# A change to a kernel

A Trainium2 kernel in raw Bass. Each change is traced through the code before it is run; then its result is given, and at the end why.

## The kernel

This version passes the check below. Parts that the changes do not touch are left out, as marked.

~~~python
import concourse.bass as bass
from concourse import mybir
from contextlib import ExitStack
def build(nc, x, src, dst, etype, ew, w0, bias0, gate_w, gate_b, w1, w3, w2, bases, w_comp, bias1, wf, out):
    fp32, bf16, i32, u32 = mybir.dt.float32, mybir.dt.bfloat16, mybir.dt.int32, mybir.dt.uint32
    f32r = mybir.dt.float32r
    ALU = mybir.AluOpType
    ACT = mybir.ActivationFunctionType
    AX = mybir.AxisListType.X
    P = 128
    N, D = x.shape
    T = N // P
    K = D // P
    EDGES = src.shape[0]
    EC = EDGES // P
    E, _, M = w1.shape
    MC = M // P
    R, B = w_comp.shape
    NBIN = wf.shape[0]
# ... lines 20 to 24 left out
    NRING = 4
    PR = 4
    ROUNDS = E // 2 // PR
    EDGE_ROUND = 1
    U = K * D
    NP = E // 2
    NOVMAX = 32
    NEG, TAKEN = -1.0e30, -3.0e30
    CELLS = N * N
    ROWS = CELLS + P
    table = nc.dram_tensor("cell_table", [ROWS, B], fp32, kind="Internal").ap()
    ctx = ExitStack()
    with ctx:
        def sb(name, shape, dt=fp32):
            return ctx.enter_context(nc.sbuf_tensor(name, shape, dt))
        def sem(name):
            return ctx.enter_context(nc.semaphore(name))
        raw = sb("raw", [P, NRING, U])
        raw2 = sb("raw2", [P, NRING, M * D // P])
        whi = sb("whi", [P, 2, U + M * D // P], f32r)
        wlo = sb("wlo", [P, 2, U + M * D // P], f32r)
        fr = sb("split_arena", [P, 6144], f32r)
        extra = sb("extra", [P, EDGES])
        areg = sb("areg", [P, EDGES])
# ... lines 49 to 52 left out
        ident = sb("ident", [P, P])
        before = sb("before", [P, P])
        onesb = sb("onesb", [P, 1], bf16)
        ones = sb("ones", [P, P])
        iota_n = sb("iota_n", [P, N], bf16)
        iota_w = sb("iota_w", [P, W])
        identb = sb("identb", [P, P], bf16)
# ... lines 60 to 81 left out
        csum_now = sb("csum_now", [P, B])
# ... lines 83 to 105 left out
        oincl = sb("oincl", [P, E])
        ov_e = sb("ov_e", [P, 1])
        ov_m = sb("ov_m", [P, 1])
        ov_k = sb("ov_k", [P, NOVMAX])
# ... lines 110 to 116 stand in the diff
        D1 = oneh[:, NH * N:2 * NH * N].rearrange("p (c n) -> p c n", n=N)
        eqb = extra[:, EDGES // 2:EDGES].bitcast(bf16).rearrange("p (c q) -> p c q", q=P)
        rel_v = raw[:, 1:4, :].rearrange("p a b -> p (a b)")[0:R, 0:EDGES]
        rel_i = rel_v.bitcast(i32)
        relh = rel_v.bitcast(bf16)[:, 0:EDGES]
        relh_c = relh.rearrange("r (p c) -> r c p", c=EC)
        keyrow = areg[:, :].rearrange("p (c q) -> p c q", q=P)
        eq = extra[:, 0:EDGES // 2].bitcast(bf16).rearrange("p (c q) -> p c q", q=P)
        atab = areg[:, 0:T * N * B].rearrange("p (t d b) -> p t d b", t=T, b=B)
        zero = pa[:, 0:ROWS * B // P // 8]
# ... lines 127 to 140 left out
        coef3 = pa[:, 1280:1280 + 3 * EC * B // 2].bitcast(bf16).rearrange("p (c i b) -> p c i b", c=EC, i=3)
# ... lines 142 to 147 left out
        yw = pa[:, 2560:3072]
        xg = fr[:, 0:2048].rearrange("p (u k q s) -> p u k q s", u=2, k=K, q=4)
        hiT = fr[:, 3072:3840].rearrange("p (h m s) -> p h m s", h=2, m=MC)
        PT = fr[:, 3840:4352].rearrange("p (u t s) -> p u t s", u=2, t=T)
# ... lines 152 to 157 stand in the diff
        ps = ctx.enter_context(nc.psum_tensor("ps", [P, 8, 512], fp32))
        s_x, s_w0, s_edges, s_ew, s_wc, s_rel = (sem(n) for n in (
            "x_loaded", "w0_loaded", "edges_loaded", "ew_loaded", "wcomp_loaded", "relations_loaded"))
        s_gate, s_gateb, s_b0, s_b1 = (sem(n) for n in ("gate_loaded", "gateb_loaded", "bias0_loaded", "bias1_loaded"))
        s_unit = [sem(f"unit{i}_loaded") for i in range(NRING)]
        s_two = [sem(f"w2_{i}_loaded") for i in range(NRING)]
        s_zeroset, s_zeroed, s_cellsum, s_scat, s_atab = (sem(n) for n in (
            "zero_set", "table_zeroed", "cell_sums_made", "scattered", "table_loaded"))
        s_const, s_dve, s_pool = sem("constants_made"), sem("dve_chain"), sem("pool_chain")
        s_key, s_onehot, s_keyrow, s_keyrow_sb, s_eq, s_relh = (sem(n) for n in (
            "key_made", "onehots_made", "keyrow_done", "keyrow_copied", "equalities_made", "relation_onehot_made"))
        s_coefps, s_coef, s_csps = sem("coef_product"), sem("coef_made"), sem("cellsum_product")
        s_adj, s_T0, s_T0sb, s_o0, s_h1, s_hT, s_hTsb = (sem(n) for n in (
            "adj_made", "adj_h_product", "adj_h_copied", "gcn_product", "h1_made", "hT_done", "hT_copied"))
        s_gT, s_gTsb, s_logit, s_score, s_sel, s_rank, s_route, s_ovtab = (sem(n) for n in (
            "gateT_done", "gateT_copied", "logits_done", "scores_made", "selected", "ranks_done", "routed", "overflow_listed"))
        s_P, s_xgp, s_xgh, s_xgl, s_PTp, s_PT = (sem(n) for n in (
            "onehot_made", "gather_done", "gathered_hi", "gathered_lo", "PT_product", "PT_copied"))
        s_uhi, s_ulo, s_uused, s_2hi, s_2lo, s_used = (sem(n) for n in (
            "unit_hi", "unit_lo", "units_used", "w2_hi", "w2_lo", "experts_used"))
        s_sg, s_hid, s_T, s_Th, s_Tl, s_gsp, s_gs = (sem(n) for n in (
            "silu_made", "hidden_made", "hidden_transposed", "hiddenT_hi", "hiddenT_lo", "slot_weight_product", "slot_weight"))
        s_yh, s_yl, s_comb, s_padded, s_h1st, s_rest, s_hb, s_ovd = (sem(n) for n in (
# ... lines 181 to 187 stand in the diff
        o_w, o_P, o_xgp, o_xg, o_gs, o_PT, o_up, o_silu, o_hh, o_T, o_Tc, o_down, o_y, o_done = (
            sem("over_" + n) for n in ("loaded", "onehot", "gather", "xg_copied", "slot_weight", "PT_copied", "up",
                                       "silu", "hidden", "transposed", "hiddenT_copied", "down", "y_copied", "done"))
        s_h2, s_zp, s_zhi, s_zlo, s_h3, s_h3T, s_h3Tsb = (sem(n) for n in (
            "h2_made", "ah_product", "ah_hi", "ah_lo", "h3_made",
            "h3T_done", "h3T_copied"))
        s_mb, s_hm, s_mrow, s_fin, s_out = (sem(n) for n in (
# ... lines 195 to 197 left out
        def _(sp):
            sp.dma_start(xcur[:, :, :], x.rearrange("(t p) d -> p t d", p=P)).then_inc(s_x, 16)
            sp.dma_start(w0_sb, w0.rearrange("(p k) o -> p k o", k=K)).then_inc(s_w0, 16)
            def load_unit(slot, e):
                one = bass.ds(e, 1)
                sp.dma_start(raw[:, slot, 0:U // 2], w1[one].rearrange("a (p k) m -> p (a k m)", k=K)).then_inc(s_unit[slot], 16)
                sp.dma_start(raw[:, slot, U // 2:U], w3[one].rearrange("a (p k) m -> p (a k m)", k=K)).then_inc(s_unit[slot], 16)
            def load_two(slot, e):
                sp.dma_start(raw2[:, slot, :], w2[bass.ds(e, 1)].rearrange("a (p k) m -> p (a k m)", k=MC)).then_inc(s_two[slot], 16)
            def load_units(q, slot, free=None):
                for i in range(2):
                    if free is not None:
                        sp.wait_ge(s_ulo, 2 * free + 2 * i + 2)
                    load_unit(slot + i, 2 * q + i)
            def load_twos(q, slot, free=None):
                for i in range(2):
                    if free is not None:
                        sp.wait_ge(s_2lo, free + i + 1)
                    load_two(slot + i, 2 * q + i)
# ... lines 217 to 240 left out
            for b in range(B + NBIN):
                e = E + b
                of = bases[b] if b < B else wf[b - B]
                sp.wait_ge(s_ulo, 2 * (e - NRING) + 2)
                for half in range(2):
                    cols = slice(half * U // 2, (half + 1) * U // 2)
                    sp.dma_start(raw[:, e % NRING, cols],
                                 of.rearrange("(p k) o -> p (k o)", k=K)[:, cols]).then_inc(s_unit[e % NRING], 16)
# ... lines 249 to 253 left out
        def _(pool):
            gp = nc.gpsimd
            chain = [0]
            def link(ins):
                chain[0] += 1
                ins.then_inc(s_pool, 1)
                pool.wait_ge(s_pool, chain[0])
# ... lines 261 to 274 left out
            gp.tensor_copy(identb[:, :], ident[:, :]).then_inc(s_const, 1)
            gp.memset(zero, 0.0).then_inc(s_zeroset, 1)
            gp.memset(fr[:, 0:3840].bitcast(fp32), 0.0).then_inc(s_padded, 1)
# ... lines 278 to 283 left out
            gp.tensor_tensor(h_r, h[:, :, :], hb[:, 0], ALU.subtract).then_inc(s_rest, 1)
            pool.wait_ge(s_h1st, 2)
            gp.tensor_tensor(h_r, h_r, hb[:, 1], ALU.subtract).then_inc(s_rest, 1)
# ... lines 287 to 292 left out
            gp.tensor_tensor(eqb, eq, before[:, :].unsqueeze(1).to_broadcast([P, EC, P]),
                             ALU.mult).then_inc(s_eq, 1)
            def two_lo(e, b, slot):
                pool.wait_ge(s_2hi, e + 1)
                gp.tensor_tensor(wlo[:, b, U:], raw2[:, slot, :], whi[:, b, U:].bitcast(fp32), ALU.subtract).then_inc(s_2lo, 1)
            for e in range(4, 8):
                two_lo(e, e % 2, e % NRING)
# ... lines 300 to 302 left out
            link(gp.tensor_scalar(idxf[:, :], key[:, :], spare[:, 0:1], None, ALU.subtract))
            link(gp.tensor_tensor(idxf[:, :], idxf[:, :], isdup[:, :], ALU.mult))
            link(gp.tensor_tensor(idxf[:, :], key[:, :], idxf[:, :], ALU.subtract))
            link(gp.tensor_copy(idx[:, :], idxf[:, :]))
            def scatter(c, one):
                if not (isinstance(c, int) and c == 0):
                    pool.wait_ge(s_scat, 16 * c)
                gp.tensor_copy(idx_now[:, :], idx[:, one])
                gp.tensor_copy(csum_now[:, :], csum[:, one, :].rearrange("p c b -> p (c b)")).then_inc(s_now, 1)
                pool.wait_ge(s_now, c + 1)
# ... lines 313 to 339 stand in the diff
                if b >= 2:
                    pool.wait_ge(s_uused, E + B + b - 1)
                gp.tensor_tensor(zz[:, b % 2, 1], hT3[:, 1].bitcast(fp32),
                                 mrow[:, b, :].unsqueeze(1).to_broadcast([P, K, N]), ALU.mult).then_inc(s_hml, 1)
        @block.scalar
        def _(act):
            sc = nc.scalar
# ... lines 347 to 357 left out
            sc.activation(den[:, 0:1], ones[:, 0:1], ACT.Sigmoid)
            act.wait_ge(s_T0, 1)
            sc.copy(hT[:, :, :], ps[:, 6:8, :].rearrange("p a (k n) -> p (a k) n", k=2)).then_inc(s_T0sb, 1)
            act.wait_ge(s_gT, 1)
            sc.copy(gT[:, :, :], ps[:, 4, 0:K * E].rearrange("p (k e) -> p k e", k=K)).then_inc(s_gTsb, 1)
            for t in range(T):
                act.wait_ge(s_y0, t + 1)
                sc.copy(y0[:, t, :], ps[:, t, :]).then_inc(s_y0sb, 1)
            act.wait_ge(s_zeroset, 1)
            tz = table.rearrange("(p r) b -> p (r b)", p=P)
            q = ROWS * B // P // 8
            for i in range(8):
                act.dma_start(tz[:, i * q:(i + 1) * q], zero).then_inc(s_zeroed, 16)
            for e in range(2):
                act.wait_ge(s_unit[e], 32)
                for half in range(2):
                    c = slice(half * U // 2, (half + 1) * U // 2)
                    sc.copy(whi[:, e, c], raw[:, e, c]).then_inc(s_uhi, 1)
            for g in range((EC + 3) // 4):
                n = min(4, EC - 4 * g)
                act.wait_ge(s_keyrow, g + 1)
                sc.copy(areg[:, g * 512:g * 512 + n * P], ps[:, g % 2, 0:n * P]).then_inc(s_keyrow_sb, 1)
            act.wait_ge(s_h1, 1)
            sc.copy(hb[:, 0], h[:, :, :]).then_inc(s_h1st, 1)
            act.wait_ge(s_hT, 1)
            sc.copy(hT[:, 0:2, :], ps[:, 2, :].rearrange("p (k n) -> p k n", k=2)).then_inc(s_hTsb, 1)
# ... lines 384 to 387 left out
            sc.copy(hb[:, 1], h_r).then_inc(s_h1st, 1)
            act.wait_ge(s_rest, 2)
            sc.copy(hb[:, 2], h_r).then_inc(s_hb, 1)
            def early(p, n):
                return isinstance(p, int) and p < n
            def times(e, slot):
                return e // NRING + 1 if isinstance(e, int) else (e - slot) // NRING + 1
            def unit_hi(e, b, slot, fill, half):
                if half == 0:
                    act.wait_ge(s_unit[slot], 32 * (fill + 1))
                    if not early(e, 2):
                        act.wait_ge(s_uused, e - 1)
                c = slice(half * U // 2, (half + 1) * U // 2)
                sc.copy(whi[:, b, c], raw[:, slot, c]).then_inc(s_uhi, 1)
            def two_hi(e, b, slot, fill):
                act.wait_ge(s_two[slot], 16 * (fill + 1))
                if not early(e, 2):
                    act.wait_ge(s_used, e - 1)
                sc.copy(whi[:, b, U:], raw2[:, slot, :]).then_inc(s_2hi, 1)
            def gathered_hi(p, u):
                act.wait_ge(s_xgp, p + 1)
                sc.copy(xg[:, u, :, 0::3, :], ps[:, 0, :].rearrange("p (k i s) -> p k i s", k=K, i=2)).then_inc(s_xgh, 1)
            def y_hi(p):
                act.wait_ge(s_used, 2 * p + 2)
                sc.copy(yy[:, 0, :], ps[:, 4, :]).then_inc(s_yh, 1)
            def pair(p, j, r, last=False):
                u = j % 2
                at, nxt = 2 * u, 2 * (1 - u)
                fill = r * (PR // 2) + j // 2
                nfill = fill + u
                def cross(i):
# ... lines 419 to 433 stand in the diff
                act.wait_ge(s_T, p + 1)
                sc.copy(own_slots(hiT[:, 0]), ps[:, 1, 0:MC * P].rearrange("p (m i s) -> p m i s", m=MC, i=2)).then_inc(s_Th, 1)
                act.wait_ge(s_PTp, p + 1)
                sc.copy(PT[:, u], ps[:, 5, 0:T * P].rearrange("p (t s) -> p t s", t=T)).then_inc(s_PT, 1)
                two_hi(2 * p + 1, 1, at + 1, fill)
# ... lines 439 to 451 stand in the diff
            with act.If(nov > 0):
                with act.Fori(0, nov) as v:
                    act.wait_ge(o_xgp, v + 1)
                    sc.copy(xw, ps[:, 0, 0:K * W].rearrange("p (k s) -> p k s", k=K)).then_inc(o_xg, 1)
                    sc.copy(PTw[0:W, :], ps[0:W, 5, 0:T * P]).then_inc(o_PT, 1)
                    act.wait_ge(o_up, v + 1)
                    sc.activation(sg[0:W, :], ps[0:W, 2, 0:M], ACT.Silu).then_inc(o_silu, 1)
# ... lines 459 to 468 stand in the diff
                    act.wait_ge(s_uused, E + b - 1)
                sc.copy(zz[:, b % 2, 0], ps[:, 2 * (b % 2):2 * (b % 2) + 2, :].rearrange("p a (k n) -> p (a k) n", k=2)).then_inc(s_zhi, 1)
            links_hi(0)
# ... lines 472 to 477 stand in the diff
            for g in range(NBIN // 2):
                act.wait_ge(s_mrow, 2 * g + 2)
                sc.copy(mrow[:, 2 * g:2 * g + 2, :], ps[:, g, :].rearrange("p (b n) -> p b n", b=2)).then_inc(s_mrow_sb, 1)
            for b in range(B, B + NBIN):
                split_next(b)
        @block.vector
        def _(dve):
            v_ = nc.vector
            chain = [0]
            def link(ins):
                chain[0] += 1
                ins.then_inc(s_dve, 1)
                dve.wait_ge(s_dve, chain[0])
            def unit_lo(e, b, slot, half):
                c = slice(half * U // 2, (half + 1) * U // 2)
                dve.wait_ge(s_uhi, 2 * e + half + 1)
                v_.tensor_tensor(wlo[:, b, c], raw[:, slot, c], whi[:, b, c].bitcast(fp32), ALU.subtract).then_inc(s_ulo, 1)
            def rsqrt(out_, in_, add):
                link(v_.tensor_scalar(nw_v[:, :], in_, add, None, ALU.add))
                link(v_.tensor_scalar(nw_i[:, :], nw_v[:, :].bitcast(i32), 1, None, ALU.logical_shift_right))
                link(v_.tensor_scalar(out_.bitcast(i32), nw_i[:, :], -1.0, float(0x5F3759DF), ALU.mult, ALU.add))
                for _ in range(3):
                    link(v_.scalar_tensor_tensor(out=nw_t[:, :], in0=out_, scalar=-0.5, in1=nw_v[:, :],
                                                 op0=ALU.mult, op1=ALU.mult))
                    link(v_.tensor_tensor(nw_t[:, :], nw_t[:, :], out_, ALU.mult))
                    link(v_.scalar_tensor_tensor(out=out_, in0=nw_t[:, :], scalar=1.5, in1=out_,
                                                 op0=ALU.add, op1=ALU.mult))
# ... lines 505 to 519 left out
            v_.scalar_tensor_tensor(out=key[:, :], in0=srcf[:, :], scalar=float(N), in1=dstf[:, :],
                                    op0=ALU.mult, op1=ALU.add).then_inc(s_key, 1)
# ... lines 522 to 541 left out
            v_.tensor_copy(links[:, :, :], ps[:, 2:4, 0:N]).then_inc(s_lk, 1)
# ... lines 543 to 554 left out
            for t in range(T):
                v_.tensor_scalar(y0[:, t, :], y0[:, t, :], dinv[:, t:t + 1], None, ALU.mult).then_inc(s_y0d, 1)
# ... lines 557 to 572 left out
            v_.tensor_tensor(coef[:, :, :], ps[:, 5, 0:EC * B].rearrange("p (c b) -> p c b", b=B),
                             ew_sb[:, :].unsqueeze(2).to_broadcast([P, EC, B]), ALU.mult).then_inc(s_coef, 1)
# ... lines 575 to 603 left out
            link(v_.tensor_tensor(gw[:, :, :], scores[:, :, :], sel[:, :, :], ALU.mult))
            link(v_.tensor_reduce(den[:, :], gw[:, :, :], AX, ALU.add))
            link(v_.reciprocal(den[:, :], den[:, :]))
            for t in range(T):
                link(v_.tensor_scalar(gw[:, t, :], gw[:, t, :], den[:, t:t + 1], SCALE, ALU.mult, ALU.mult))
            dve.wait_ge(s_rank, 1)
            link(v_.scalar_tensor_tensor(out=rankm[:, :, :], in0=ps[:, 5, 0:T * E].rearrange("p (t e) -> p t e", t=T),
                                         scalar=1.0, in1=sel[:, :, :], op0=ALU.add, op1=ALU.mult))
            link(v_.tensor_scalar(rankm[:, :, :], rankm[:, :, :], -1.0, None, ALU.add))
            def early(p, n):
                return isinstance(p, int) and p < n
            iota_b = iota_w[:, :].unsqueeze(1).to_broadcast([P, 2, W])
            def make_onehots(p, u):
                if not early(p, 2):
                    dve.wait_ge(s_PTp, p - 1)
                for t in range(T):
                    ranks = rankm[:, t, bass.ds(2 * p, 2)].unsqueeze(2).to_broadcast([P, 2, W])
# ... lines 621 to 625 left out
            unit_lo(1, 1, 1, 1)
            link(v_.tensor_copy(gwb[:, :, :, 0], gw[:, :, :]))
            link(v_.tensor_tensor(gw_r[:, :, :], gw[:, :, :], gwb[:, :, :, 0], ALU.subtract))
            link(v_.tensor_copy(gwb[:, :, :, 1], gw_r[:, :, :]))
# ... lines 630 to 638 stand in the diff
                                 xg[:, u, :, 0::3, :].bitcast(fp32), ALU.subtract).then_inc(s_xgl, 1)
            def slot_weights(p):
                dve.wait_ge(s_gsp, p + 1)
                for i in range(2):
# ... lines 643 to 645 left out
            def y_lo(p):
                dve.wait_ge(s_yh, p + 1)
                v_.tensor_tensor(yy[:, 1, :], ps[:, 4, :], yy[:, 0, :].bitcast(fp32), ALU.subtract).then_inc(s_yl, 1)
            def pair(p, j, last=False, twos=False):
                u = j % 2
                at, nxt = 2 * u, 2 * (1 - u)
                def add_parts(i):
                    dve.wait_ge(s_cross, 2 * p + i + 1)
# ... lines 654 to 661 stand in the diff
                v_.scalar_tensor_tensor(out=hid, in0=act13[:, M:2 * M], scalar=gs[:, 0:1], in1=sg,
# ... lines 663 to 685 stand in the diff
                        make_onehots(p + 2, j % 2)
            def list_windows():
                dve.wait_ge(s_sel, 2)
                link(v_.tensor_scalar(ovc[:, :], cnt[:, :], float(W), None, ALU.is_gt))
                for q in range(2, N // W):
                    link(v_.scalar_tensor_tensor(out=ovc[:, :], in0=cnt[:, :], scalar=float(W * q), in1=ovc[:, :],
                                                 op0=ALU.is_gt, op1=ALU.add))
                link(v_.tensor_tensor_scan(out=oincl[:, :], data0=ones[:, 0:E], data1=ovc[:, :], initial=0.0,
                                           op0=ALU.mult, op1=ALU.add))
                link(v_.tensor_scalar(osel[:, :], oincl[:, :], pidx[:, 0:1], None, ALU.is_le))
                link(v_.tensor_reduce(ov_e[:, :], osel[:, :], AX, ALU.add))
                link(v_.tensor_tensor(osel[:, :], osel[:, :], ovc[:, :], ALU.mult))
                link(v_.tensor_reduce(ov_m[:, :], osel[:, :], AX, ALU.add))
                link(v_.tensor_tensor(ov_m[:, :], pidx[:, :], ov_m[:, :], ALU.subtract))
                link(v_.tensor_scalar(ov_m[:, :], ov_m[:, :], 1.0, float(W), ALU.add, ALU.mult))
                v_.tensor_scalar(ov_d[:, 0:NOVMAX], ident[:, 0:NOVMAX], ov_e[:, 0:1], None, ALU.mult)
                v_.tensor_scalar(ov_d[:, NOVMAX:], ident[:, 0:NOVMAX], ov_m[:, 0:1], None, ALU.mult).then_inc(s_ovd, 1)
                dve.wait_ge(s_coef, 1)
                link(v_.tensor_copy(coef3[:, :, 0, :], coef[:, :, :]))
                link(v_.tensor_tensor(coef[:, :, :], coef[:, :, :], coef3[:, :, 0, :], ALU.subtract))
                link(v_.tensor_copy(coef3[:, :, 1, :], coef[:, :, :]))
                link(v_.tensor_tensor(coef[:, :, :], coef[:, :, :], coef3[:, :, 1, :], ALU.subtract))
# ... lines 708 to 712 left out
            v_.tensor_copy(dup[:, :], ps[:, 5, EC * B:EC * (B + 1)])
            v_.tensor_copy(csum[:, :, :], ps[:, 5, 0:EC * B].rearrange("p (c b) -> p c b", b=B)).then_inc(s_cellsum, 1)
            o = EC * (B + 1)
            v_.tensor_copy(ov_i[:, 0:NOVMAX], ps[:, 5, o:o + NOVMAX])
            v_.tensor_copy(ov_k[:, :], ps[:, 5, o + NOVMAX:o + 2 * NOVMAX]).then_inc(o_done, 1)
            v_.tensor_copy(ov_i[:, NOVMAX:NOVMAX + 1], oincl[:, E - 1:E]).then_inc(s_ovtab, 1)
# ... lines 719 to 725 stand in the diff
            with dve.If(nov > 0):
                with dve.Fori(0, nov) as v:
                    e = dve.value_load(ov_i[0:1, bass.ds(v, 1)], min_val=0, max_val=E - 1)
                    for t in range(T):
                        last = v_.scalar_tensor_tensor(
                            out=Pb[:, 0, t, 0:W], in0=rankm[:, t, bass.ds(e, 1)].to_broadcast([P, W]),
                            scalar=ov_k[:, bass.ds(v, 1)], in1=iota_w[:, :], op0=ALU.subtract, op1=ALU.is_equal)
# ... lines 733 to 737 left out
                    v_.scalar_tensor_tensor(out=hid[0:W, :], in0=ps[0:W, 2, M:2 * M], scalar=gs[0:W, 0:1], in1=sg[0:W, :],
                                            op0=ALU.mult, op1=ALU.mult).then_inc(o_hh, 1)
# ... lines 740 to 742 left out
            dve.wait_ge(s_comb, NP)
            for t in range(T):
                link(v_.tensor_tensor(xcur[:, t, :], xcur[:, t, :], ps[:, 6 + t, :], ALU.add))
            norm_stats()
            for t in range(T):
# ... lines 748 to 760 stand in the diff
                                 zz[:, b % 2, 0].bitcast(fp32), ALU.subtract).then_inc(s_zlo, 1)
            links_lo(0)
# ... lines 763 to 771 stand in the diff
                last = v_.tensor_scalar(h[:, t, :], xcur[:, t, :], mv[:, t, 0:1], rstd[:, t:t + 1],
                                        ALU.subtract, ALU.mult)
            last.then_inc(s_h3, 1)
            dve.wait_ge(s_h3, 1)
            link(v_.memset(above[:, :, 0:1], 1.0))
# ... lines 777 to 788 stand in the diff
                             hT3[:, 0].bitcast(fp32), ALU.subtract).then_inc(s_h3Tsb, 1)
            dve.wait_ge(s_h3Tsb, 2)
            def masked(b, eng, ns, part, done):
                eng.wait_ge(s_mrow_sb, b // 2 + 1)
                if b >= 2:
                    eng.wait_ge(s_uused, E + B + b - 1)
# ... lines 795 to 806 stand in the diff
            mm = nc.tensor.matmul
            tr = nc.tensor.transpose
            def transpose_h(bank, done):
                for k in range(K):
                    for t in range(T):
                        o = (k % 2) * N + t * P
                        last = tr(ps[:, bank + k // 2, o:o + P], h[:, t, k::K], ident[:, :])
                last.then_inc(done, 1)
# ... lines 815 to 817 left out
            def count(c):
                pe.wait_ge(s_onehot, c + 1)
                for t in range(T):
                    last = mm(ps[:, 2 + t, 0:N], S1[:, c % NH, t * P:(t + 1) * P], D1[:, c % NH, :],
# ... lines 822 to 827 left out
            for t in range(T):
                for k in range(K):
                    last = mm(ps[:, t, :], hT[:, k, t * P:(t + 1) * P], w0_sb[:, k, :],
# ... lines 831 to 833 left out
            for k in range(K):
                last = tr(ps[:, 4, k * E:(k + 1) * E], gate_sb[:, k::K], ident[0:E, 0:E])
# ... lines 836 to 860 left out
            for t in range(T):
                for st in range(T):
                    pe.wait_ge(s_y0d, st + 1)
# ... lines 864 to 882 left out
            mm(ps[:, 5, 2 * E:3 * E], ones[:, :], sel[:, 0, :], start=True, stop=False)
            mm(ps[:, 5, 2 * E:3 * E], ones[:, :], sel[:, 1, :], start=False, stop=True).then_inc(s_rank, 1)
            def split_product(out_, pairs, n, start=True, stop=True):
                for k in range(n):
                    (xh, xl), (wh, wl) = pairs(k)
                    mm(out_, xh, wh, start=start and k == 0, stop=False, skip_group_check=True)
                    mm(out_, xh, wl, start=False, stop=False, skip_group_check=True)
                    last = mm(out_, xl, wh, start=False, stop=stop and k == n - 1, skip_group_check=True)
                return last
            def gather(p, u):
                pe.wait_ge(s_P, p + 1)
                for k in range(K):
                    for i in range(3):
                        for t in range(T):
                            last = mm(ps[:, 0, k * P:(k + 1) * P], hb[:, i, t, k::K], Pb[:, u, t, :],
                                      start=i == 0 and t == 0, stop=i == 2 and t == T - 1)
                last.then_inc(s_xgp, 1)
            def weights(p, u):
                for t in range(T):
                    last = mm(ps[:, 1, MC * P:MC * P + 6], Pb[:, u, t, :],
# ... lines 903 to 905 left out
            def units(b, half, c):
                return [w[:, b, 0:U].rearrange("p (a k m) -> p a k m", a=2, k=K)[:, :, c, :] for w in (whi, wlo)]
            def up(p, u, i):
                pe.wait_ge(s_ulo, 2 * (2 * p + i) + 2)
                for k in range(K):
                    tokens = xg[:, u, k, 2 * i:2 * i + 2, :].rearrange("p q s -> p (q s)")
                    for part, w in enumerate(units(i, 0, k)):
# ... lines 913 to 919 stand in the diff
                              MC, start=i == 0, stop=i == 1).then_inc(s_used, 1)
            def combine(p, u, start):
                pe.wait_ge(s_yl, p + 1)
                pe.wait_ge(s_PT, p + 1)
                for t in range(T):
                    for h_ in range(2):
                        last = mm(ps[:, 6 + t, :], PT[:, u, t, :], yy[:, h_, :], start=start and h_ == 0, stop=True,
                                  skip_group_check=True)
                last.then_inc(s_comb, 1)
            def round_(r, last=False):
                for j in range(PR):
                    p = r * PR + j
                    u = j % 2
                    first = isinstance(p, int) and p == 0
                    more = not (last and j == PR - 1)
                    pe.wait_ge(s_xgl, p + 1)
                    up(p, u, 0)
                    if not (isinstance(p, int) and p < 2):
                        combine(p - 2, u, isinstance(p, int) and p == 2)
# ... lines 939 to 965 left out
            pe.wait_ge(s_PT, PR * EDGE_ROUND)
# ... lines 967 to 972 left out
            mm(ps[:, 5, o:o + 2 * NOVMAX], ones[:, :], ov_d[:, :], start=True, stop=True).then_inc(s_csps, 1)
# ... lines 974 to 979 left out
            pe.wait_ge(s_Tl, NP)
# ... lines 981 to 985 left out
            with pe.If(nov > 0):
                with pe.Fori(0, nov) as v:
# ... lines 988 to 991 left out
                    for t in range(T):
                        mm(ps[0:W, 1, MC * P:MC * P + 3], Pb[:, 0, t, 0:W], gwb[:, t, one, :].rearrange("p e i -> p (e i)"),
                           start=t == 0, stop=t == T - 1, skip_group_check=True)
                    for k in range(K):
                        for i in range(3):
                            for t in range(T):
                                last = mm(ps[:, 0, k * W:(k + 1) * W], hb[:, i, t, k::K], Pb[:, 0, t, 0:W],
# ... lines 999 to 1002 left out
                    w13 = extra[:, 0:U].rearrange("p (a k m) -> p a k m", a=2, k=K)
                    for k in range(K):
                        last = mm(ps[0:W, 2, :], xw[:, k, :], w13[:, :, k, :], start=k == 0, stop=k == K - 1)
                    last.then_inc(o_up, 1)
                    pe.wait_ge(o_hh, v + 1)
                    for m in range(MC):
                        last = tr(ps[:, 1, m * P:(m + 1) * P], hid[:, m::MC], ident[:, :])
                    last.then_inc(o_T, 1)
                    pe.wait_ge(o_Tc, v + 1)
                    for m in range(MC):
                        last = mm(ps[0:W, 4, :], hw[:, m, :], extra[:, U + m * D:U + (m + 1) * D],
# ... lines 1014 to 1016 left out
                    for t in range(T):
                        last = mm(ps[:, 6 + t, :], PTw[0:W, t * P:(t + 1) * P], yw[0:W, :], start=False, stop=True,
                                  skip_group_check=True)
                    last.then_inc(o_done, 1)
            def unit_parts(e, k):
                return [w[:, e % 2, k * D:(k + 1) * D] for w in (whi, wlo)]
# ... lines 1023 to 1034 stand in the diff
                if b + 1 < B:
                    links_product(b + 1)
                pe.wait_ge(s_zlo, b + 1)
                pe.wait_ge(s_ulo, 2 * (E + b) + 2)
                for t in range(T):
# ... lines 1040 to 1053 stand in the diff
                pe.wait_ge(s_hml, b + 1)
                pe.wait_ge(s_ulo, 2 * (E + B + b) + 2)
                for t in range(T):
# ... lines 1057 to 1063 stand in the diff
def kernel(**inputs):
    import numpy as _np
    import concourse.bacc as _bacc
    from concourse import mybir as _mybir
# ... lines 1068 to 1079 left out
~~~

## The check

Each version is built for the chip and then run in the instruction-level simulator with its race detector on. The run must end, and the outputs must be finite and agree with the reference within bounds. A version can fail by a data race, a semaphore race, a deadlock, NaN or inf, wrong values, a read of memory that it has not written, or a refusal by the build. The simulator fills memory that was never written with NaN and refuses most reads of bytes that still belong to an earlier tile.

## Change 1, to the kernel above

~~~diff
--- before.py
+++ after.py
@@ -110,7 +110,7 @@
         ov_i = sb("ov_i", [P, NOVMAX + 1], i32)
         bins = sb("bins", [P, NBIN + 1])
         above = sb("above", [P, T, NBIN + 1])
-        binm = sb("binm", [P, T, NBIN])
+        binm = sb("binm", [P, T, NBIN], bf16)
         NH = EC // 2
         oneh = extra[:, 0:NH * N].bitcast(bf16)
         S1 = oneh[:, 0:NH * N].rearrange("p (c n) -> p c n", n=N)
@@ -152,6 +152,9 @@
         yy = fr[:, 4352:5376].rearrange("p (h d) -> p h d", h=2)
         zz = fr[:, 0:4096].rearrange("p (u h k n) -> p u h k n", u=2, h=2, k=K)
         mrow = extra[:, 0:NBIN * N].rearrange("p (b n) -> p b n", b=NBIN)
+        h2s = fr[:, 4096:6144].rearrange("p (h t d) -> p h t d", h=2, t=T)
+        def cells(w, b):
+            return w[:, b % 2, U:U + T * N].rearrange("p (t d) -> p t d", t=T)
         hT3 = fr[:, 4096:6144].rearrange("p (h k n) -> p h k n", h=2, k=K)
         def own_slots(blocks):
             return blocks.rearrange("p a (j s) -> p a j s", j=3)[:, :, 0::2, :]
@@ -181,7 +184,9 @@
             "y_hi", "y_lo", "combined", "padding_zeroed", "thirds_act", "rests_pool", "h_thirds_made", "overflow_diag"))
         s_wcb = sem("wcomp_thirds_made")
         s_mrow_sb, s_hml, s_h0 = sem("mask_rows_copied"), sem("masked_lo_made"), sem("h0_made")
-        s_now = sem("chunk_in_place")
+        s_now, s_2last = sem("chunk_in_place"), sem("last_w2_lo")
+        s_ahi, s_alo, s_h2hi, s_h2lo, s_rel_out, s_bin_out = (sem(n) for n in (
+            "cells_hi", "cells_lo", "h2_hi", "h2_lo", "relational_sum_done", "binned_sum_done"))
         s_cross, s_sum = sem("second_rows_moved"), sem("parts_added")
         s_ohread, s_y0, s_y0sb, s_lk, s_lkT, s_y0d = (sem(n) for n in (
             "onehots_read", "xw_product", "xw_copied", "links_copied", "links_transposed", "xw_scaled"))
@@ -313,27 +318,25 @@
                 gp.tensor_tensor(waiter[:, :], spare[:, :], spare[:, :], ALU.add)
                 gp.indirect_dma_start(out=table, out_offset=bass.IndirectOffsetOnAxis(ap=idx_now[:, :], axis=0),
                                       in_=csum_now[:, :], in_offset=None, compute_op=ALU.add).then_inc(s_scat, 16)
-            CHUNKS = 6
-            FULL = EC // CHUNKS
+            CHUNKS = PR + 1
+            FULL = (EC - 1) // CHUNKS
             scatter(0, slice(0, 1))
             with pool.Fori(EDGE_ROUND, EDGE_ROUND + FULL) as r:
                 for j in range(PR):
-                    c = 1 + (r - EDGE_ROUND) * CHUNKS + 3 * (j // 2) + 2 * (j % 2)
+                    c = 1 + (r - EDGE_ROUND) * CHUNKS + (j + 1 if j else 0)
                     for i in range(2):
                         two_lo(2 * (r * PR + j) + i, i, 2 * (j % 2) + i)
-                        if i <= 1 - j % 2:
+                        if i == 0 or j == 0:
                             scatter(c + i, bass.ds(c + i, 1))
-            for r in range(EDGE_ROUND + FULL, ROUNDS):
-                for j in range(PR):
-                    for i in range(2):
-                        two_lo(2 * (r * PR + j) + i, i, 2 * (j % 2) + i)
-                    c = 1 + FULL * CHUNKS + (r - EDGE_ROUND - FULL) * PR + j
-                    if c < EC:
+            for p in range(PR * (EDGE_ROUND + FULL), NP - 1):
+                for i in range(2):
+                    two_lo(2 * p + i, i, 2 * (p % 2) + i)
+                    c = 1 + FULL * CHUNKS + p - PR * (EDGE_ROUND + FULL)
+                    if i == 0 and c < EC:
                         scatter(c, slice(c, c + 1))
-                    elif c == EC:
-                        pool.wait_ge(s_scat, 16 * EC)
-                        pool.dma_start(areg[:, 0:T * N * B].rearrange("p (t r) -> p t r", t=T),
-                                       table[0:CELLS, :].rearrange("(t p d) b -> p t (d b)", t=T, p=P)).then_inc(s_atab, 16)
+            pool.wait_ge(s_scat, 16 * EC)
+            pool.dma_start(areg[:, 0:T * N * B].rearrange("p (t r) -> p t r", t=T),
+                           table[0:CELLS, :].rearrange("(t p d) b -> p t (d b)", t=T, p=P)).then_inc(s_atab, 16)
             pool.wait_ge(s_h3Tsb, 2)
             for b in range(NBIN):
                 pool.wait_ge(s_mrow_sb, b // 2 + 1)
@@ -419,15 +422,17 @@
                     act.wait_ge(s_uused, 2 * p + i + 1)
                     sc.copy(act13[i * W:(i + 1) * W, :], ps[(1 - i) * W:(2 - i) * W, 2 + i, :]).then_inc(s_cross, 1)
                 cross(0)
-                unit_hi(2 * p + 2, 0, nxt, nfill, 0)
-                unit_hi(2 * p + 2, 0, nxt, nfill, 1)
+                if not last:
+                    unit_hi(2 * p + 2, 0, nxt, nfill, 0)
+                    unit_hi(2 * p + 2, 0, nxt, nfill, 1)
                 cross(1)
-                unit_hi(2 * p + 3, 1, nxt + 1, nfill, 0)
                 if not last:
+                    unit_hi(2 * p + 3, 1, nxt + 1, nfill, 0)
                     gathered_hi(p + 1, 1 - u)
                 act.wait_ge(s_sum, 2 * p + 2)
                 sc.activation(sg, act13[:, 0:M], ACT.Silu).then_inc(s_sg, 1)
-                unit_hi(2 * p + 3, 1, nxt + 1, nfill, 1)
+                if not last:
+                    unit_hi(2 * p + 3, 1, nxt + 1, nfill, 1)
                 two_hi(2 * p, 0, at, fill)
                 if not early(p, 1):
                     y_hi(p - 1)
@@ -439,13 +444,25 @@
             def round_(r, last=False):
                 for j in range(PR):
                     pair(r * PR + j, j, r, last and j == PR - 1)
+            def cells_hi(b):
+                if b >= 3:
+                    act.wait_ge(s_zp, b - 1)
+                sc.copy(cells(whi, b), atab[:, :, :, b]).then_inc(s_ahi, 1)
             act.wait_ge(s_padded, 1)
             gathered_hi(0, 0)
             round_(0)
             with act.Fori(1, ROUNDS - 1) as r:
                 round_(r)
             round_(ROUNDS - 1, last=True)
+            def unit_hi_late(e):
+                for half in range(2):
+                    unit_hi(e, e % 2, e % NRING, e // NRING, half)
+            unit_hi_late(E)
             y_hi(NP - 1)
+            unit_hi_late(E + 1)
+            act.wait_ge(s_atab, 16)
+            act.wait_ge(s_used, E)
+            cells_hi(1)
             act.wait_ge(s_ovtab, 1)
             nov = act.value_load(ov_i[0:1, NOVMAX:NOVMAX + 1], min_val=0, max_val=NOVMAX - 1)
             act.wait_ge(s_comb, NP)
@@ -459,10 +476,10 @@
                     act.wait_ge(o_T, v + 1)
                     sc.copy(hw, ps[:, 1, 0:MC * P].rearrange("p (m s) -> p m s", m=MC)[:, :, 0:W]).then_inc(o_Tc, 1)
             def split_next(b):
-                e = E + b + 2
                 if b + 2 < B + NBIN:
-                    for half in range(2):
-                        unit_hi(e, b % 2, e % NRING, e // NRING, half)
+                    unit_hi_late(E + b + 2)
+            act.wait_ge(s_h2, 1)
+            sc.copy(h2s[:, 0], h[:, :, :]).then_inc(s_h2hi, 1)
             def links_hi(b):
                 act.wait_ge(s_zp, b + 1)
                 if b >= 2:
@@ -472,6 +489,8 @@
             for b in range(B):
                 if b + 1 < B:
                     links_hi(b + 1)
+                if b + 2 < B:
+                    cells_hi(b + 2)
                 split_next(b)
             act.wait_ge(s_h3T, 1)
             sc.copy(hT3[:, 0], ps[:, 4:6, :].rearrange("p a (k n) -> p (a k) n", k=2)).then_inc(s_h3Tsb, 1)
@@ -630,9 +649,9 @@
             link(v_.tensor_tensor(gw_r[:, :, :], gw_r[:, :, :], gwb[:, :, :, 1], ALU.subtract))
             v_.tensor_copy(gwb[:, :, :, 2], gw_r[:, :, :]).then_inc(s_route, 1)
             v_.tensor_copy(cnt[:, :], ps[:, 5, T * E:T * E + E]).then_inc(s_sel, 1)
-            def two_lo(e, b, slot):
+            def two_lo(e, b, slot, done):
                 dve.wait_ge(s_2hi, e + 1)
-                v_.tensor_tensor(wlo[:, b, U:], raw2[:, slot, :], whi[:, b, U:].bitcast(fp32), ALU.subtract).then_inc(s_2lo, 1)
+                v_.tensor_tensor(wlo[:, b, U:], raw2[:, slot, :], whi[:, b, U:].bitcast(fp32), ALU.subtract).then_inc(done, 1)
             def gathered_lo(p, u):
                 dve.wait_ge(s_xgh, p + 1)
                 v_.tensor_tensor(xg[:, u, :, 1:3, :], ps[:, 0, :].rearrange("p (k i s) -> p k i s", k=K, i=2),
@@ -654,8 +673,9 @@
                     rows = slice(i * W, (i + 1) * W)
                     v_.tensor_tensor(act13[rows, :], act13[rows, :], ps[rows, 2 + i, :], ALU.add).then_inc(s_sum, 1)
                 add_parts(0)
-                unit_lo(2 * p + 2, 0, nxt, 0)
-                unit_lo(2 * p + 2, 0, nxt, 1)
+                if not last:
+                    unit_lo(2 * p + 2, 0, nxt, 0)
+                    unit_lo(2 * p + 2, 0, nxt, 1)
                 add_parts(1)
                 dve.wait_ge(s_gs, p + 1)
                 dve.wait_ge(s_sg, p + 1)
@@ -663,23 +683,23 @@
                                         op0=ALU.mult, op1=ALU.mult).then_inc(s_hid, 1)
                 if not last:
                     gathered_lo(p + 1, 1 - u)
-                unit_lo(2 * p + 3, 1, nxt + 1, 0)
+                    unit_lo(2 * p + 3, 1, nxt + 1, 0)
                 if twos:
-                    two_lo(2 * p, 0, at)
+                    two_lo(2 * p, 0, at, s_2last if last else s_2lo)
                 if not early(p, 1):
                     y_lo(p - 1)
                 dve.wait_ge(s_Th, p + 1)
                 v_.tensor_tensor(own_slots(hiT[:, 1]), ps[:, 1, 0:MC * P].rearrange("p (m i s) -> p m i s", m=MC, i=2),
                                  own_slots(hiT[:, 0]).bitcast(fp32), ALU.subtract).then_inc(s_Tl, 1)
-                unit_lo(2 * p + 3, 1, nxt + 1, 1)
                 if not last:
+                    unit_lo(2 * p + 3, 1, nxt + 1, 1)
                     slot_weights(p + 1)
                 if twos:
-                    two_lo(2 * p + 1, 1, at + 1)
+                    two_lo(2 * p + 1, 1, at + 1, s_2last if last else s_2lo)
             def round_(r, last=False):
                 for j in range(PR):
                     p = r * PR + j
-                    pair(p, j, last and j == PR - 1, twos=early(p, 2))
+                    pair(p, j, last and j == PR - 1, twos=early(p, 2) or (last and j == PR - 1))
                     if isinstance(p, int) and p == 1:
                         list_windows()
                     if not (last and j >= PR - 2):
@@ -719,7 +739,16 @@
             with dve.Fori(EDGE_ROUND, ROUNDS - 1) as r:
                 round_(r)
             round_(ROUNDS - 1, last=True)
+            def unit_lo_late(e):
+                for half in range(2):
+                    unit_lo(e, e % 2, e % NRING, half)
+            def cells_lo(b):
+                dve.wait_ge(s_ahi, b)
+                v_.tensor_tensor(cells(wlo, b), atab[:, :, :, b], cells(whi, b).bitcast(fp32), ALU.subtract).then_inc(s_alo, 1)
+            unit_lo_late(E)
             y_lo(NP - 1)
+            unit_lo_late(E + 1)
+            cells_lo(1)
             dve.wait_ge(s_ovtab, 1)
             nov = dve.value_load(ov_i[0:1, NOVMAX:NOVMAX + 1], min_val=0, max_val=NOVMAX - 1)
             dve.wait_ge(s_comb, NP)
@@ -748,13 +777,14 @@
                 last = v_.tensor_scalar(h[:, t, :], xcur[:, t, :], mv[:, t, 0:1], rstd[:, t:t + 1],
                                         ALU.subtract, ALU.mult)
             last.then_inc(s_h2, 1)
+            dve.wait_ge(s_h2hi, 1)
+            v_.tensor_tensor(h2s[:, 1], h[:, :, :], h2s[:, 0].bitcast(fp32), ALU.subtract).then_inc(s_h2lo, 1)
             dve.wait_ge(s_b1, 16)
             for t in range(T):
                 link(v_.tensor_tensor(xcur[:, t, :], xcur[:, t, :], bias1_sb[:, :], ALU.add))
             def split_next(b):
                 if b + 2 < B + NBIN:
-                    for half in range(2):
-                        unit_lo(E + b + 2, b % 2, (E + b + 2) % NRING, half)
+                    unit_lo_late(E + b + 2)
             def links_lo(b):
                 dve.wait_ge(s_zhi, b + 1)
                 v_.tensor_tensor(zz[:, b % 2, 1], ps[:, 2 * (b % 2):2 * (b % 2) + 2, :].rearrange("p a (k n) -> p (a k) n", k=2),
@@ -763,9 +793,12 @@
             for b in range(B):
                 if b + 1 < B:
                     links_lo(b + 1)
-                split_next(b)
-            dve.wait_ge(s_uused, E + B)
-            for t in range(T):
+                if b + 2 < B:
+                    cells_lo(b + 2)
+                if b + 1 < B:
+                    split_next(b)
+            for t in range(T):
+                dve.wait_ge(s_rel_out, t + 1)
                 link(v_.tensor_tensor(xcur[:, t, :], xcur[:, t, :], ps[:, 4 + t, :], ALU.add))
             norm_stats()
             for t in range(T):
@@ -777,12 +810,7 @@
             link(v_.memset(above[:, :, NBIN:NBIN + 1], 0.0))
             for t in range(T):
                 link(v_.tensor_scalar(above[:, t, 1:NBIN], bins[:, 1:NBIN], h[:, t, 0:1], None, ALU.is_lt))
-            link(v_.tensor_tensor(binm[:, :, :], above[:, :, 0:NBIN], above[:, :, 1:NBIN + 1], ALU.subtract))
-            for b in range(NBIN):
-                for t in range(T):
-                    last = v_.tensor_scalar(areg[:, (b * T + t) * P:(b * T + t + 1) * P], ident[:, :],
-                                            binm[:, t, b:b + 1], None, ALU.mult)
-            last.then_inc(s_mb, 1)
+            v_.tensor_tensor(binm[:, :, :], above[:, :, 0:NBIN], above[:, :, 1:NBIN + 1], ALU.subtract).then_inc(s_mb, 1)
             dve.wait_ge(s_h3T, 1)
             dve.wait_ge(s_h3Tsb, 1)
             v_.tensor_tensor(hT3[:, 1], ps[:, 4:6, :].rearrange("p a (k n) -> p (a k) n", k=2),
@@ -795,12 +823,13 @@
                 ns.tensor_tensor(zz[:, b % 2, part], hT3[:, part].bitcast(fp32),
                                  mrow[:, b, :].unsqueeze(1).to_broadcast([P, K, N]), ALU.mult).then_inc(done, 1)
             masked(0, dve, v_, 0, s_hm)
+            split_next(B - 1)
             for b in range(NBIN):
                 if b + 1 < NBIN:
                     masked(b + 1, dve, v_, 0, s_hm)
                 split_next(B + b)
-            dve.wait_ge(s_uused, E + B + NBIN)
-            for t in range(T):
+            for t in range(T):
+                dve.wait_ge(s_bin_out, t + 1)
                 v_.tensor_tensor(xcur[:, t, :], xcur[:, t, :], ps[:, 6 + t, :], ALU.add).then_inc(s_fin, 1)
         @block.tensor
         def _(pe):
@@ -913,7 +942,10 @@
                         last = mm(ps[:, 2 + i, :], tokens, w, start=k == 0 and part == 0, stop=k == K - 1 and part == 1)
                 last.then_inc(s_uused, 1)
             def down(p, i):
-                pe.wait_ge(s_2lo, 2 * p + i + 1)
+                if isinstance(p, int) and p == NP - 1:
+                    pe.wait_ge(s_2last, i + 1)
+                else:
+                    pe.wait_ge(s_2lo, 2 * p + i + 1)
                 cols = slice(i * W, i * W + P)
                 split_product(ps[:, 4, :], lambda m: ([hiT[:, h_, m, cols] for h_ in range(2)],
                                                       [w[:, i, U + m * D:U + (m + 1) * D] for w in (whi, wlo)]),
@@ -1023,12 +1055,20 @@
             pe.wait_ge(s_h2, 1)
             pe.wait_ge(s_atab, 16)
             def links_product(b):
+                if b == 1:
+                    pe.wait_ge(s_h2lo, 1)
+                if b >= 1:
+                    pe.wait_ge(s_alo, b)
                 if b >= 2:
                     pe.wait_ge(s_zlo, b - 1)
                 for k in range(K):
-                    for st in range(T):
-                        last = mm(ps[:, 2 * (b % 2) + k // 2, (k % 2) * N:(k % 2 + 1) * N], h[:, st, k::K],
-                                  atab[:, st, :, b], start=st == 0, stop=st == T - 1)
+                    to = ps[:, 2 * (b % 2) + k // 2, (k % 2) * N:(k % 2 + 1) * N]
+                    if b == 0:
+                        for st in range(T):
+                            last = mm(to, h[:, st, k::K], atab[:, st, :, b], start=st == 0, stop=st == T - 1)
+                    else:
+                        last = split_product(to, lambda st: ([h2s[:, h_, st, k::K] for h_ in range(2)],
+                                                             [cells(w, b)[:, st, :] for w in (whi, wlo)]), T)
                 last.then_inc(s_zp, 1)
             links_product(0)
             for b in range(B):
@@ -1040,14 +1080,19 @@
                     last = split_product(ps[:, 4 + t, :],
                                          lambda k: ([zz[:, b % 2, h_, k, t * P:(t + 1) * P] for h_ in range(2)], unit_parts(b, k)),
                                          K, start=b == 0, stop=b == B - 1)
-                last.then_inc(s_uused, 1)
+                    if b == B - 1:
+                        last.then_inc(s_rel_out, 1)
+                if b < B - 1:
+                    last.then_inc(s_uused, 1)
+                else:
+                    mm(ps[:, 0, 0:1], identb[:, :], onesb[:, :], start=True, stop=True).then_inc(s_uused, 1)
             pe.wait_ge(s_h3, 1)
             transpose_h(4, s_h3T)
             pe.wait_ge(s_mb, 1)
             for b in range(NBIN):
                 for t in range(T):
-                    last = mm(ps[:, b // 2, (b % 2) * N + t * P:(b % 2) * N + (t + 1) * P], ones[:, :],
-                              areg[:, (b * T + t) * P:(b * T + t + 1) * P], start=True, stop=True)
+                    last = mm(ps[:, b // 2, (b % 2) * N + t * P:(b % 2) * N + (t + 1) * P],
+                              binm[:, t, b:b + 1].to_broadcast([P, P]), identb[:, :], start=True, stop=True)
                 last.then_inc(s_mrow, 1)
             for b in range(NBIN):
                 pe.wait_ge(s_hm, b + 1)
@@ -1057,7 +1102,10 @@
                     last = split_product(ps[:, 6 + t, :],
                                          lambda k: ([zz[:, b % 2, h_, k, t * P:(t + 1) * P] for h_ in range(2)], unit_parts(b, k)),
                                          K, start=b == 0, stop=b == NBIN - 1)
-                last.then_inc(s_uused, 1)
+                    if b == NBIN - 1:
+                        last.then_inc(s_bin_out, 1)
+                if b < NBIN - 1:
+                    last.then_inc(s_uused, 1)
 _INS = ["x", "src", "dst", "edge_type_32", "edge_weight1", "L0_gnn_weight", "L0_gnn_bias", "L0_ffn_gate_w",
         "L0_ffn_gate_b", "L0_ffn_w1", "L0_ffn_w3", "L0_ffn_w2", "L1_gnn_bases", "L1_gnn_w_comp",
         "L1_gnn_h_bias", "L1_ffn_W"]
~~~

### Trace

**Step 1. The hunks, in order.**
- `binm` becomes bf16.
- New views: `h2s` = fr[4096:6144], and `cells(w, b)` = w[:, b%2, U:U+T*N].
- New semaphores: `s_2last`, `s_ahi`, `s_alo`, `s_h2hi`, `s_h2lo`, `s_rel_out`, `s_bin_out`.
- Pool: scatter chunks go to 5 per round, the tail loop ends at NP-2, and the table load follows it.
- ACT: the last pair drops units E and E+1, which move to `unit_hi_late`. `cells_hi` and the `h2s` copy are added.
- DVE: `two_lo` takes a `done` semaphore and the last pair does its own. `unit_lo_late`, `cells_lo` and `h2s[:, 1]` are added. Output waits become per-t, the areg diagonal blocks go, and `split_next(B - 1)` moves.
- PE: `down` of the last pair waits on `s_2last`. `links_product` is split for b>=1, a one-column matmul is added in bank 0, and mask rows come from a broadcast `binm`.

**Step 2. Sizes.** K*N fills two banks at (k%2)*N, which fits N=256, T=2, K=4, D=512. U/2 = K*M gives M=256, U=2048, MC=2. The w2 part is M*D/P = 1024 columns and `cells` needs 512, so it fits. `h2s` is 2*2*512 = 2048, exactly fr[4096:6144]. The table zero of 8 equal parts suggests B=8. The old chunk loop fits EC=34, E=64 (NP=32, ROUNDS=8). These are inferred, since the sizes are not printed. SBUF use shrinks.

**Step 3. Are all chunks scattered once and in order?** FULL = 33//5 = 6. Chunk 0 goes first. At r=1 the base is 1: j=0 gives 1 and 2, j=1 gives 3, j=2 gives 4, j=3 gives 5. At r=4 it is 16..20, and at r=6 it is 26..30. The tail has p from 28 to 30: p=28, i=0 gives c=31; p=29 gives 32 and p=30 gives 33, both below EC. So 34 scatters, and `pool.wait_ge(s_scat, 16 * EC)` waits for 544, which is reached. Weights covered are e up to 61.

**Step 4. Who makes e=62 and 63?** DVE, with `twos=... or (last and j == PR - 1)`, adding to `s_2last`. The last round is a Python int, so p==31 and `pe.wait_ge(s_2last, i + 1)` sees 1 and 2 from DVE alone. `s_2lo` ends at 62. Printed waits on it: down(30,1) needs 62 and `load_twos` needs e-3, at most 60. Lines 217-240 are left out. Could wlo[0, U:] be overwritten under down(30,0)? e=62 replaces e=60. `two_hi(62)` waits `s_used` 61, which is down(30,0), and DVE waits `s_2hi` 63 behind it. For e=63, `s_used` 62 covers e=61.

**Step 5. Last pair deadlock?** ACT does Silu, `two_hi(62)` on down(30,0), then `y_hi(30)` on down(30,1). Those need `s_2lo` 61 and 62 from Pool, which needs `s_2hi` up to 62 and the ends of its own earlier scatters. DVE has produced `hid` before it waits for `s_2hi` 63, and ACT needs only `s_T` and `s_PTp` before `two_hi(63)`. No cycle is visible.

**Step 6. Late units.** `unit_hi_late(64)` uses slot 0, fill 16, so `s_unit[0]` >= 544. Units 0..60 give 16 fills and 64 the seventeenth, and SP needs `s_ulo` 122, done by unit 60. The copy waits `s_uused` 63, i.e. up(31,0), and unit 65 waits 64. `unit_lo` follows `s_uhi` 129..132 in the same order as ACT. The last up needs `s_ulo` 128, made by pair 30. The order holds.

**Step 7. Cells in whi/wlo.** `cells_hi(1)` waits `s_atab` 16 and `s_used` 64, so down(31) has read both upper halves, and down itself waited `s_2last` for DVE's reads. `cells_hi(2)` writes half 0, also covered. `cells_hi(3)` waits `s_zp` 2, the end of product 1. b=7 waits 6, product 5. Each product waited `s_alo` for its b, so DVE's read of the old whi cell is over as well. `cells_lo(b)` waits `s_ahi` b, which carries the same order to wlo. Product b waits `s_alo` b.

**Step 8. Does this loop run through?** `cells_lo(1)` is before the overflow block. On `s_h2`, ACT copies `h2s[:, 0]`, DVE answers with `s_h2lo`, and product 1 goes. b=0: `links_hi(1)`, `cells_hi(2)`, then unit 66 waits `s_uused` 65, the b=0 sum, needing only `s_zlo` 1 and unit 64. b=1: product 2 has `s_alo` 2. At b=7 ACT makes unit 73 after `s_uused` 72, while DVE goes on to `s_rel_out`. DVE takes unit 73 after `masked(0)`. Bin 0 needs unit 72 only, and bin 1 needs 73. ACT's mask-row copy stands after unit 73's hi copy and does not wait for its lo part. No circle.

**Step 9. `h2s` against neighbours in fr.** It covers part of PT and all of yy. ACT writes after `s_h2`, which DVE raises after `dve.wait_ge(s_comb, NP)`. The overflow block's waits and views are partly left out. hT3 reuses the bytes after `s_h3T`, behind every product on PE; the skill's tensor engine page says matmuls start and complete in program order. `h` is rewritten only after DVE waited `s_h2hi` and `s_rel_out`, so its readers are finished.

**Step 10. PSUM.** DVE reads bank 4 after `s_rel_out` 1 while PE fills bank 5: different banks. Next PE touches bank 0 for one column. Readers of banks 0-3 finished with `s_zlo` B, waited by PE before the last sum. The bank-4 transposes wait `s_h3`. Banks 6 and 7 behave alike under `s_bin_out`. In `links_product` two k groups share a bank, but the first is finished before the second starts; the PSUM page of the Trainium skill says the start clears bits, not data.

**Step 11. Counts of `s_uused`.** 64 + 8 + NBIN-1. The highest printed wait is E+B+NBIN-2, by the last unit and by `masked(NBIN-1)`. The one-column matmul supplies E+B, and it finishes behind the sum, so overwriting unit 71's buffers is ordered.

**Step 12. Mask rows.** out[m, n] = sum over p of binm[p]*I[p, n] = binm[n], the same row as before. Values are 0 and 1, exact in bf16, and `identb` is bf16 too. The stationary operand has step 0; the skill's fast-load range runs from -1023 to 1024 and includes 0. `s_mb` follows the DVE write directly. `areg` now keeps atab, with no later writer. The 1-column matmul reads `identb` and `onesb`, both bf16.

**Step 13. Values of the split.** hi*hi + hi*lo + lo*hi drops only lo*lo, as in the other split products. Both operands are f32r, ACT writes hi and DVE the difference. b=0 stays fp32.

**Step 14. Weighing.** No fault follows from the printed lines. The riskiest access is `cells_hi(b)` over buffers PE still reads. It is closed by `act.wait_ge(s_used, E)` for 1 and 2 and `act.wait_ge(s_zp, b - 1)` afterwards. The left-out SP waits and overflow views remain as risk. The forecast is that the version passes.

Verdict before the run: it passes the check (chance of passing: 83 in 100).

### Result

The version passed the check.

## Why change 1 passed

A near version failed with a semaphore race:

~~~text
SemaphoreRace: DVE (I-2032) increments semaphore 160:w2_lo from 62 to 63 and is not ordered after PE (I-3750)'s wait for it >= 62, which can be met by Pool (I-584) (incremented it to 62) and also by this update: on hardware the wait may pass after either.
~~~

From that version to this one:

~~~diff
--- before.py
+++ after.py
@@ -185,5 +185,5 @@
         s_wcb = sem("wcomp_thirds_made")
         s_mrow_sb, s_hml, s_h0 = sem("mask_rows_copied"), sem("masked_lo_made"), sem("h0_made")
-        s_now = sem("chunk_in_place")
+        s_now, s_2last = sem("chunk_in_place"), sem("last_w2_lo")
         s_ahi, s_alo, s_h2hi, s_h2lo, s_rel_out, s_bin_out = (sem(n) for n in (
             "cells_hi", "cells_lo", "h2_hi", "h2_lo", "relational_sum_done", "binned_sum_done"))
@@ -650,7 +650,7 @@
             v_.tensor_copy(gwb[:, :, :, 2], gw_r[:, :, :]).then_inc(s_route, 1)
             v_.tensor_copy(cnt[:, :], ps[:, 5, T * E:T * E + E]).then_inc(s_sel, 1)
-            def two_lo(e, b, slot):
+            def two_lo(e, b, slot, done):
                 dve.wait_ge(s_2hi, e + 1)
-                v_.tensor_tensor(wlo[:, b, U:], raw2[:, slot, :], whi[:, b, U:].bitcast(fp32), ALU.subtract).then_inc(s_2lo, 1)
+                v_.tensor_tensor(wlo[:, b, U:], raw2[:, slot, :], whi[:, b, U:].bitcast(fp32), ALU.subtract).then_inc(done, 1)
             def gathered_lo(p, u):
                 dve.wait_ge(s_xgh, p + 1)
@@ -686,5 +686,5 @@
                     unit_lo(2 * p + 3, 1, nxt + 1, 0)
                 if twos:
-                    two_lo(2 * p, 0, at)
+                    two_lo(2 * p, 0, at, s_2last if last else s_2lo)
                 if not early(p, 1):
                     y_lo(p - 1)
@@ -696,5 +696,5 @@
                     slot_weights(p + 1)
                 if twos:
-                    two_lo(2 * p + 1, 1, at + 1)
+                    two_lo(2 * p + 1, 1, at + 1, s_2last if last else s_2lo)
             def round_(r, last=False):
                 for j in range(PR):
@@ -943,5 +943,8 @@
                 last.then_inc(s_uused, 1)
             def down(p, i):
-                pe.wait_ge(s_2lo, 2 * p + i + 1)
+                if isinstance(p, int) and p == NP - 1:
+                    pe.wait_ge(s_2last, i + 1)
+                else:
+                    pe.wait_ge(s_2lo, 2 * p + i + 1)
                 cols = slice(i * W, i * W + P)
                 split_product(ps[:, 4, :], lambda m: ([hiT[:, h_, m, cols] for h_ in range(2)],
~~~

The easiest place to break was the hand-over of the last pair's w2 low parts from Pool to DVE. Pool's tail now stops at `range(PR * (EDGE_ROUND + FULL), NP - 1)`, and DVE makes e=62 and e=63.

In the near version both engines incremented `s_2lo`. PE's `down(30, 1)` waits for 62, meant for Pool's e=61. DVE's `two_lo` for e=62 itself waits only for `s_2hi` 63. ACT raises that after `act.wait_ge(s_used, e - 1)` with 61, which is `down(30, 0)`, and of `s_2lo` that needed only 61. No printed line therefore orders DVE's increment after Pool's e=61 or after PE's wait for 62. The message says this: DVE's step from 62 to 63 is not ordered after the wait for `>= 62`, which Pool I-584 or this update can meet. If DVE came first, `down(30, 1)` could read `wlo[:, 1, U:]` before Pool finished it (not run). The message implies the rule: an increment that a `>=` wait did not count, but that could meet it in place of one that it counted, must be ordered after that wait or after the increments that the wait counted.

Here `s_2last if last else s_2lo` sends DVE's two increments elsewhere, and `pe.wait_ge(s_2last, i + 1)` reads them for p == NP - 1. The wait for 62 can be met only by the Pool chain. The early hand-over is safe because e=4 on Pool follows `s_sum` 6, which DVE raises after its e=3.

On a chip. No chip run of this version is shown, and a pass in the simulator leaves that open.

The trace in hindsight. Step 4 decided it: it found that `s_2last` "sees 1 and 2 from DVE alone" and that `s_2lo` ends at 62. It did not say why a shared count would race; it tested only buffer overwriting.

Step 8 is false in "needing only `s_zlo` 1 and unit 64": the b=0 sum stands behind `links_product(1)`, which also waits for `s_h2lo` 1 and `s_alo` 1. "Bin 0 needs unit 72 only" also omits `s_hm` 1 and `s_hml` 1. Neither changes the order found.

Step 2's B=8, EC=34 and E=64 are inferences, and step 4's "at most 60" rests on `load_twos` calls left out. The pass settles, for the simulator and the paths that ran, the doubts on left-out SP waits and overflow views, and the build accepts the step-0 `binm` operand.

To carry over. When part of a counted job moves to another engine, check whether the new engine's increment can arrive before the old engine's last one while a wait for that last count is open; a separate semaphore removes the ambiguity.
